# A change to a kernel

A Trainium2 kernel in raw Bass. Each change is traced through the code before it is run; then its result is given, and at the end why.

## The inputs

From the reference program:

~~~python
kernel_name = 'mk_vit_tower_d2_tok_img256_r4_8f6474'
~~~

The reference program's inputs, by name, type and shape:

~~~text
x: float32 [128, 1, 64, 1000]
L0_tok_weight: float32 [1600, 64]
L0_tok_bias: float32 [64]
L0_attn_Wq: float32 [64, 64]
L0_attn_Wk: float32 [64, 64]
L0_attn_Wv: float32 [64, 64]
L0_attn_Wo: float32 [64, 64]
L0_ffn_router_w1: float32 [64, 32]
L0_ffn_router_b1: float32 [32]
L0_ffn_router_w2: float32 [32, 6]
L0_ffn_router_b2: float32 [6]
L0_ffn_expert_w1: float32 [6, 64, 64]
L0_ffn_expert_b1: float32 [6, 64]
L0_ffn_expert_w2: float32 [6, 64, 64]
L0_ffn_expert_b2: float32 [6, 64]
L0_ffn_expert_w3: float32 [6, 64, 64]
L0_ffn_expert_b3: float32 [6, 64]
L1_attn_Wq_comp: float32 [64, 64]
L1_attn_Wkv_comp: float32 [64, 64]
L1_attn_Wqc: float32 [64, 48]
L1_attn_Wqr: float32 [64, 16]
L1_attn_Wkc: float32 [64, 48]
L1_attn_Wkr: float32 [64, 16]
L1_attn_Wv: float32 [64, 64]
L1_ffn_router_w: float32 [8, 64]
L1_ffn_w1: float32 [8, 64, 64]
L1_ffn_b1: float32 [8, 64]
L1_ffn_w2: float32 [8, 64, 64]
L1_ffn_b2: float32 [8, 64]
~~~

## The kernel

This version passes the check below. Parts that the changes do not touch are left out, as marked.

~~~python
from contextlib import ExitStack
import concourse.bass as bass
import numpy as np
from concourse import mybir
F32 = mybir.dt.float32
F32R = mybir.dt.float32r
BF16 = mybir.dt.bfloat16
ALU = mybir.AluOpType
ACT = mybir.ActivationFunctionType
AX_X = mybir.AxisListType.X
B = 128
R = 64
T = 1000
PW, SW = 25, 12
L = (T - PW) // SW + 1
D = 64
G = 8
NG = B // G
NPAIR = G // 2
HALF = NPAIR * L
E0, E1 = 6, 8
EP = 8
RH = 32
ROPE0 = 48
EPS = 1e-5
BIG = 1e30
CP = 32
NR = 3 * CP
# ... lines 29 to 35 stand in the diff
    l = np.arange(L)
    count = np.maximum(l, 1).astype(np.float32)
    relu_mask = (l[:, None] <= l[None, :]).astype(np.float32) / count[None, :]
    causal_bias = np.where(l[None, :] <= l[:, None], 0.0, -BIG).astype(np.float32)
    half = (D - ROPE0) // 2
    theta = (np.float32(1.0) / np.power(np.float32(10000.0), np.arange(half, dtype=np.float32) / np.float32(half))).astype(np.float32)
    angle = (np.arange(L, dtype=np.float32)[:, None] * theta[None, :]).astype(np.float32)
    cos, sin = np.cos(angle).astype(np.float32), np.sin(angle).astype(np.float32)
    rope = np.zeros((2, 2, 2, D - ROPE0, L), np.float32)
    place = np.zeros((2, 2, 2, D - ROPE0, 2, D), np.float32)
    for r in range(D - ROPE0):
        rope[:, 0, :, r], rope[:, 1, :, r] = cos[:, r // 2], sin[:, r // 2]
        for s in (0, 1):
            place[:, 0, s, r, s, ROPE0 + r] = 1.0
            place[:, 1, s, r, s, ROPE0 + r + 1 - 2 * (r % 2)] = 1.0 - 2.0 * (r % 2)
    out = {
        "c_ident": np.eye(128, dtype=np.float32),
        "c_relu_mask": relu_mask,
        "c_causal_bias": causal_bias,
        "c_rope": rope.reshape(128, L),
        "c_place": place.reshape(128, 128),
    }
    for tag, E in (("0", E0), ("1", E1)):
        sel = np.zeros((2, 2, CP, E // 2, 2, D), np.float32)
        part = np.zeros((3, CP, 3), np.float32)
        for i in range(3):
            part[i, :, i] = 1.0
            for e in range(E):
                sel[0, 0, EP * i + e, e // 2, e % 2, :] = 1.0
                sel[1, 0, EP * i + e, e // 2, (e + (E == E0)) % 2, :] = 1.0
        out["c_sel" + tag] = sel.reshape(4 * CP, E // 2 * 2 * D)
        out["c_part" + tag] = part.reshape(NR, 3)
        out["c_first" + tag] = np.tile((E - np.arange(E)).astype(np.float32), (L, 1))
    return out
def in_groups(step, first=0):
    for g in range(first, NG):
        step(g)
def exists(g):
    return 0 <= g < NG
def wait(eng, sem, value):
    if value > 0:
        eng.wait_ge(sem, value)
def go(program, stops=-1):
    while stops and next(program, program) is not program:
        stops -= 1
class Chain:
    def __init__(self, eng, sem):
        self.eng, self.sem, self.k = eng, sem, 0
    def mark(self, ins):
        ins.then_inc(self.sem, 1)
        self.k += 1
    def settle(self):
        if self.k:
            self.eng.wait_ge(self.sem, self.k)
    def __call__(self, ins):
        self.mark(ins)
        self.settle()
class Tiles:
    pass
def slots(t, g):
    return t[:, g * G:g * G + G, :]
def slot(t, g, b):
    return t[:, g * G + b, :]
def column(t, g, b):
    return t[:, g * G + b:g * G + b + 1]
def build(nc, A, out):
    with ExitStack() as ctx:
        def sb(name, shape, dt=F32):
            return ctx.enter_context(nc.sbuf_tensor(name, shape, dt))
        psum = ctx.enter_context(nc.psum_tensor("bank", [128, 8, 512], F32))
        banks = [psum[:, i, :] for i in range(8)]
        h = sb("h", [L, B, D])
        stats = sb("stats", [L, B, 6])
        mean = sb("mean", [L, B])
        rstd = sb("rstd", [L, B])
        tmp = sb("tmp", [L, 3, B])
        centred = sb("centred", [L, G, D])
        ident = sb("ident", [128, 128])
        ident16 = sb("ident16", [128, 128], BF16)
        def sem(name):
            return ctx.enter_context(nc.semaphore(name))
        attn = [relu_weights(nc, A, sb, sem, ident), rope_weights(nc, A, sb, sem, ident)]
        moe = [moe_weights(nc, A, sb, sem, layer) for layer in (0, 1)]
        shared = (h, stats, mean, rstd, tmp, centred)
# ... lines 120 to 135 stand in the diff
            def _(sp):
                P.sync(sp)
                N.sync(sp)
            @block.gpsimd
            def _(pool):
                for stage in (P, R, M, S, N):
                    stage.gpsimd(pool)
            @block.scalar
            def _(act):
                p, r, m, s, n = (stage.scalar(act) for stage in (P, R, M, S, N))
                go(p, NU - 1)
                go(r, 1)
                go(p)
                go(r, NG - 4)
                for f in range(4):
                    go(r, 1)
                    go(m, 1)
                go(m, 1)
                go(s, 1)
                go(m)
                go(s, 2 * (NG - 3) + 1)
                for f in range(3):
                    go(n, 1)
                    go(s, 2)
                go(n, 1)
                go(s)
                go(n)
            @block.tensor
            def _(pe):
                p, r, m, s, n = (stage.tensor(pe) for stage in (P, R, M, S, N))
                go(p, NU - 1)
                for _ in range(3):
                    go(p, 1)
                    go(r, 1)
                go(p)
                go(r, 3 * (NG - 4))
                for f in range(4):
                    go(r, 1)
                    if f:
                        go(m, 1)
# ... lines 176 to 201 left out
            def _(dve):
                p, r, m, s, n = (stage.vector(dve) for stage in (P, R, M, S, N))
# ... lines 204 to 230 left out
def zeroed_tiles(sb, sem):
    Z = Tiles()
    Z.v = [sb(f"v{p}", [128, NPAIR * 2 * D]) for p in range(4)]
    Z.pt = [sb(f"pt{p}", [128, G, L]) for p in (0, 1)]
    Z.cp = sb("cp", [L, 2 * G, 3, CP], BF16)
    Z.ct = [sb(f"ct{p}", [128, G, L], BF16) for p in (0, 1)]
    Z.rh = sb("rh", [2 * RH + 1, HALF])
    Z.pool_cleared, Z.dve_cleared = sem("z_pool_cleared"), sem("z_dve_cleared")
    return Z
def stage_patches(nc, A, stack, new_sem, banks, h, stats, ident, ident16, attn, moe, following):
    def sb(name, shape, dt=F32):
        return stack.enter_context(nc.sbuf_tensor(name, shape, dt))
    def sem(name):
        return new_sem(name)
# ... lines 245 to 262 left out
    def sync(sp):
# ... lines 264 to 273 left out
        for W in moe:
            W.load(sp)
    def gpsimd(pool):
        for W in (*attn, *moe):
            W.clear(pool)
        for f in range(AHEAD):
            following.normalise(pool, f)
    def scalar(act):
        for s in (0, 1):
            act.dma_start(weight[s * R:(s + 1) * R, :, :], w).then_inc(weights, 16)
        for s in (0, 1):
            act.dma_start(bias[s * D:(s + 1) * D, :], b1).then_inc(consts, 16)
        act.dma_start(ident[:], A["c_ident"]).then_inc(consts, 16)
        act.wait_ge(consts, 3 * 16)
        for u in range(NU):
# ... lines 289 to 297 left out
    def tensor(pe):
        pe.wait_ge(weights, 2 * 16)
        def turn(u):
# ... lines 301 to 304 left out
            for s in (0, 1):
                pe.wait_ge(activated, 2 * u + 1 + s)
                for j in range(NPAIR):
                    mm = pe.transpose(turn_bank[s][0:L, 128 * j:128 * j + 128], fm[u % 2][s][:, L * j:L * j + L], ident[:])
            mm.then_inc(turned, 1)
        def window(u, c, s, t, j0, j1):
            m = c // SW
            return pe.matmul(sum_bank[u % 2][s][t * D:(t + 1) * D, L * j0:L * j1], weight[s * R:(s + 1) * R, c, :],
                             cols[u % 2][s * R:(s + 1) * R, c % SW, 2 * j0 + t:2 * j1:2, m:m + L],
                             start=(c == 0), stop=(c == PW - 1))
        for u in range(NU):
# ... lines 316 to 322 left out
            else:
# ... lines 324 to 326 left out
                for c in range(PW):
                    if u == NU - 1 and c == 9:
                        turn(u - 1)
                    if u == NU - 1 and c in (13, 18):
                        yield
                    for s in (0, 1):
                        for t in (0, 1):
                            mm = window(u, c, s, t, 0, NPAIR)
            mm.then_inc(summed, 1)
            if 1 <= u < NU - 1:
                turn(u - 1)
            if u in MULTIPLY_IN:
                k = MULTIPLY_IN.index(u)
                for i in (0, 1):
                    attn[i].multiply(pe, k, banks[6 + i])
            yield
        turn(NU - 1)
    def vector(dve):
        scale = following.scale(dve, 0)
        def part(g, q):
            u, k = g // 2, NPAIR * (g % 2) + 2 * q
            dve.wait_ge(loaded[g % 3][q], g // 3 * 16 + 16)
            if u >= 2:
                dve.wait_ge(summed, u - 1)
            src, dst = image[g % 3][:, 2 * q:2 * q + 2, :], cols[u % 2][:, :, k:k + 2, :]
            dve.tensor_copy(dst[:, :, :, 0:NBLOCK - 1], src[:, :, 0:(NBLOCK - 1) * SW].rearrange("p k (m c) -> p c k m", c=SW))
            dve.tensor_copy(dst[:, 0, :, NBLOCK - 1:NBLOCK], src[:, :, (NBLOCK - 1) * SW:(NBLOCK - 1) * SW + 1]).then_inc(parted, 1)
        def store(u):
            dve.wait_ge(turned, u + 1)
            for s in (0, 1):
                ins = dve.tensor_copy(h[:, UNIT * u + s:UNIT * u + UNIT:2, :], turn_bank[s][0:L, :].rearrange("p (b d) -> p b d", d=D))
            ins.then_inc(stored, 1)
        def statistics(g):
            dve.wait_ge(stored, g // 2 + 1)
            for b in range(G):
                ins = dve.bn_stats(slot(stats, g, b), slot(h, g, b))
            ins.then_inc(following.counted, 1)
        for i in range(4):
            part(i // 2, i % 2)
        dve.wait_ge(consts, 3 * 16)
        dve.tensor_copy(ident16[:], ident[:]).then_inc(own, 1)
        for u in range(NU):
# ... lines 369 to 377 stand in the diff
                statistics(2 * u - 1)
            if u in MULTIPLY_IN:
                k = MULTIPLY_IN.index(u)
                for i in (0, 1):
                    attn[i].put(dve, k, banks[6 + i])
            if u in SCALE_IN:
                go(scale, 3)
        go(following.scale(dve, 1))
        yield
        store(NU - 1)
        yield
        statistics(NG - 2)
    P = Tiles()
    P.sync, P.gpsimd, P.scalar, P.tensor, P.vector = sync, gpsimd, scalar, tensor, vector
    P.parted, P.activated, P.stored = parted, activated, stored
    return P
class LayerNorm:
    def __init__(self, sem, name, shared, xn, halves, previous, ends):
        self.h, self.stats, self.mean, self.rstd, self.tmp, self.centred = shared
        self.xn = xn
        self.halves = halves
        self.previous = previous
        self.ends = ends
        self.counted = sem(name + "_counted")
        self.own, self.scaled = sem(name + "_own"), sem(name + "_scaled")
        self.shifted, self.normed = sem(name + "_shifted"), sem(name + "_normed")
        self.k = 0
    def mark(self, ins):
        self.k += 1
        ins.then_inc(self.own, 1)
    def link(self, dve, ins):
        self.mark(ins)
        dve.wait_ge(self.own, self.k)
    def scale(self, dve, part):
        first, end = ((0,) + self.ends)[part:part + 2]
        cols = slice(G * first, G * end)
        even, odd = self.stats[:, cols, 1], self.stats[:, cols, 4]
        var, d, q = (self.tmp[:, i, cols] for i in range(3))
        n, bits = D // 2, mybir.dt.int32
        dve.wait_ge(self.counted, end)
        if self.previous is not None:
            dve.wait_ge(self.previous.normed, end)
        self.mark(dve.scalar_tensor_tensor(q, self.stats[:, cols, 2], EPS * D, self.stats[:, cols, 5], ALU.add, ALU.add))
        self.link(dve, dve.tensor_tensor(d, even, odd, ALU.subtract))
        yield
        self.mark(dve.scalar_tensor_tensor(self.mean[:, cols], d, -0.5, even, ALU.mult, ALU.add))
        self.link(dve, dve.scalar_tensor_tensor(var, d, float(n * n) / D / D, d, ALU.mult, ALU.mult))
        self.link(dve, dve.scalar_tensor_tensor(var, q, 1.0 / D, var, ALU.mult, ALU.add))
        yield
        self.link(dve, dve.tensor_scalar(d.bitcast(bits), var.bitcast(bits), 1, None, ALU.arith_shift_right))
        self.link(dve, dve.tensor_scalar(d.bitcast(bits), d.bitcast(bits), -1, 0x5F3759DF, ALU.mult, ALU.add))
        yield
        self.link(dve, dve.tensor_tensor(q, d, d, ALU.mult))
        self.link(dve, dve.tensor_tensor(q, q, var, ALU.mult))
        yield
        self.link(dve, dve.scalar_tensor_tensor(q, q, -10.0 / 3, q, ALU.add, ALU.mult))
        self.link(dve, dve.scalar_tensor_tensor(d, q, 5.0, d, ALU.add, ALU.mult))
        yield
        self.link(dve, dve.tensor_tensor(q, d, d, ALU.mult))
        self.link(dve, dve.scalar_tensor_tensor(q, q, -0.5 * 0.375 ** 3, var, ALU.mult, ALU.mult))
        dve.scalar_tensor_tensor(self.rstd[:, cols], q, 1.5 * 0.375, d, ALU.add, ALU.mult).then_inc(self.scaled, 1)
    def count(self, dve, g):
        for b in range(G):
            ins = dve.bn_stats(slot(self.stats, g, b), slot(self.h, g, b))
        ins.then_inc(self.counted, 1)
    def rows(self, g):
        return self.xn[g % 3][:].rearrange("p (b d) -> p b d", d=D)
# ... lines 445 to 456 left out
def relu_weights(nc, A, sb, sem, ident):
    W = Tiles()
    raw = sb("ra_raw", [D, 4, D])
    wo_t = sb("ra_wo_t", [D, D])
    W.qk = sb("ra_w_qk", [128, 128])
    W.vo = sb("ra_w_vo", [128, 128])
    W.mask = sb("ra_mask", [L, L])
# ... lines 464 to 471 left out
    def multiply(pe, k, bank):
        if k == 0:
# ... lines 474 to 476 left out
            pe.transpose(bank[0:D, 3 * D:4 * D], raw[:, 3, :], ident[0:D, 0:D]).then_inc(in_bank, 1)
# ... lines 478 to 490 left out
    W.clear, W.load, W.multiply, W.put = clear, load, multiply, place
    W.placed, W.n_placed = placed, 5
    return W
def rope_weights(nc, A, sb, sem, ident):
    W = Tiles()
# ... lines 496 to 498 left out
    W.w = sb("sa_w", [128, 4, 128])
    W.place = sb("sa_place", [128, 128])
    W.rope = sb("sa_rope", [128, L])
    W.bias = sb("sa_bias", [L, L])
# ... lines 503 to 516 left out
    def multiply(pe, k, bank):
        if k == 0:
            pe.wait_ge(loaded, 10 * 16)
            for i in (0, 1):
                mm = pe.transpose(bank[0:D, D * i:D * i + D], comp[:, i, :], ident[0:D, 0:D])
# ... lines 522 to 542 left out
    W.clear, W.load, W.multiply, W.put = clear, load, multiply, place
    W.placed, W.n_placed = placed, 15
    return W
def stage_relu_attention(nc, stack, new_sem, psum, h, stats, ident, weights, mine, following, Z, before):
    def sb(name, shape, dt=F32):
        return stack.enter_context(nc.sbuf_tensor(name, shape, dt))
    def sem(name):
        return new_sem("ra_" + name)
    xt = [sb(f"ra_xt{p}", [128, HALF]) for p in (0, 1)]
    q = [sb(f"ra_q{p}", [128, HALF]) for p in (0, 1)]
    W = weights[0]
    x_bank, q_bank, v_bank, o_bank = psum[:, 0, :], psum[:, 1, :], psum[:, 6, :], [psum[:, 7, :], psum[:, 5, :]]
    s_bank = psum[0:L, 2:4, :].rearrange("p s (j c) -> p (s j) c", c=128)[:, :, 0:L]
    normed = mine.normed
    v, pt = Z.v, Z.pt
# ... lines 558 to 567 left out
    def gpsimd(pool):
        pool.wait_ge(before.parted, 4 * NU)
        for t in (*v, *Z.ct, Z.cp, Z.rh):
            pool.memset(t[:], 0.0).then_inc(Z.pool_cleared, 1)
        pool.wait_ge(Z.pool_cleared, 8)
        pool.memset(Z.rh[2 * RH:2 * RH + 1, :], 1.0).then_inc(Z.pool_cleared, 1)
        pool.wait_ge(Z.pool_cleared, 9)
        def step(f):
            wait(pool, x_turned, f - 2)
            mine.normalise(pool, f)
        in_groups(step, AHEAD)
        pool.wait_ge(normed, NG)
        for f in range(AHEAD):
            following.normalise(pool, f)
    def scalar(act):
# ... lines 583 to 585 left out
        def copy_qv(g):
# ... lines 587 to 591 left out
            if g == 0:
                act.wait_ge(Z.pool_cleared, 4)
# ... lines 594 to 606 left out
    def tensor(pe):
        def turn(g):
            pe.wait_ge(normed, g + 1)
            wait(pe, x_ready, g)
            if g == 0:
                pe.wait_ge(before.activated, 2 * NU - 2)
            for j in range(NPAIR):
                mm = pe.transpose(x_bank[:, L * j:L * j + L], mine.rows(g)[:, 2 * j:2 * j + 2, :], ident[0:L, 0:L])
# ... lines 615 to 629 left out
        def mix(g):
# ... lines 631 to 633 left out
            if g == 1:
                pe.wait_ge(before.stored, NU)
# ... lines 636 to 644 left out
        def score(g):
            pe.wait_ge(q_ready, g + 1)
            if g == 0:
                pe.wait_ge(before.activated, 2 * NU)
# ... lines 649 to 655 left out
        for g in range(NG):
            score(g)
            yield
            if exists(g + 2):
                turn(g + 2)
            if exists(g + 1):
                project(g + 1)
            yield
            if exists(g - 1):
                mix(g - 1)
            yield
        mix(NG - 1)
    def vector(dve):
        scale_mine, scale_next = mine.scale(dve, 2), following.scale(dve, 0)
        for i, t in enumerate(pt):
            dve.memset(t[:], 0.0).then_inc(Z.dve_cleared, 1)
        dve.wait_ge(Z.dve_cleared, 2)
        yield
        def add(g):
            dve.wait_ge(mixed, g + 1)
            dve.tensor_tensor(slots(h, g), o_bank[g % 2][0:L, :].rearrange("p (b d) -> p b d", d=D), slots(h, g), ALU.add).then_inc(added, 1)
        def statistics(g):
            dve.wait_ge(added, g + 1)
            for b in range(G):
                ins = dve.bn_stats(slot(stats, g, b), slot(h, g, b))
            ins.then_inc(following.counted, 1)
        def weigh(g):
            dve.wait_ge(scored, g + 1)
            wait(dve, mixed, g - 1)
            dve.scalar_tensor_tensor(
                pt[g % 2][0:L], s_bank, 0.0, W.mask[:].unsqueeze(1).broadcast_to([L, G, L]), ALU.max, ALU.mult).then_inc(weighed, 1)
        for g in range(NG):
            weigh(g)
            yield
            if exists(g - 2):
                statistics(g - 2)
            if exists(g - 1):
                add(g - 1)
            if g == 0:
# ... lines 695 to 701 stand in the diff
        add(NG - 1)
    R = Tiles()
    R.gpsimd, R.scalar, R.tensor, R.vector = gpsimd, scalar, tensor, vector
    R.added = added
    return R
def stage_rope_attention(nc, stack, new_sem, psum, h, stats, ident, W, mine, following, Z, before):
    def sb(name, shape, dt=F32):
        return stack.enter_context(nc.sbuf_tensor(name, shape, dt))
    def sem(name):
        return new_sem("sa_" + name)
    w, rope, bias = W.w, W.rope, W.bias
    xt = [sb(f"sa_xt{p}", [128, HALF]) for p in (0, 1)]
    turned = sb("sa_turned", [128, NPAIR, L])
    qk = [sb(f"sa_qk{p}", [128, 2, HALF]) for p in (0, 1)]
    masked = [sb(f"sa_masked{p}", [L, G, L]) for p in (0, 1)]
    top = sb("sa_top", [L, G])
    low = [sb(f"sa_low{p}", [L, G]) for p in (0, 1)]
    prob = [sb(f"sa_prob{p}", [L, G, L]) for p in (0, 1)]
    total = [sb(f"sa_total{p}", [L, G]) for p in (0, 1)]
    share = sb("sa_share", [L, G])
    mixed_sb = sb("sa_mixed", [L, G, D])
    unused = sb("sa_unused", [L, 1])
    xo_bank, rv_bank = psum[:, 0, :], psum[:, 1, :]
    qk_bank, p_bank = psum[:, 2:4, 0:HALF], psum[0:L, 4:6, 0:HALF]
    s_bank = psum[0:L, 6:8, :].rearrange("p s (j c) -> p (s j) c", c=128)[:, :, 0:L]
    normed = mine.normed
    v, pt = Z.v, Z.pt
    x_turned = sem("x_turned")
    x_ready = sem("x_ready")
    r_done = sem("r_done")
    r_turned = sem("r_turned")
    qk_done = sem("qk_done")
    qk_ready = sem("qk_ready")
    v_done = sem("v_done")
    v_ready = sem("v_ready")
    scored = sem("scored")
    biased = sem("biased")
    topped = sem("topped")
    shifted = sem("shifted")
# ... lines 741 to 744 left out
    shared = sem("shared")
# ... lines 746 to 748 left out
    S = Tiles()
    def gpsimd(pool):
        def step(f):
            wait(pool, x_turned, f - 2)
            mine.normalise(pool, f)
        in_groups(step, AHEAD)
        pool.wait_ge(normed, NG)
        for f in range(AHEAD):
            following.normalise(pool, f)
    def scalar(act):
# ... lines 759 to 773 left out
        def raise_(g):
            act.wait_ge(shifted, g + 1)
            wait(act, p_turned, g - 1)
            wait(act, shared, g - 1)
            for b in range(G):
                act.activation(prob[g % 2][:, b, :], masked[g % 2][:, b, :], ACT.Exp, bias=low[g % 2][:, b:b + 1], scale=SCALE,
# ... lines 780 to 801 left out
    def tensor(pe):
        def turn(g):
# ... lines 804 to 806 left out
            for j in range(NPAIR):
                mm = pe.transpose(xo_bank[:, L * j:L * j + L], mine.rows(g)[:, 2 * j:2 * j + 2, :], ident[0:L, 0:L])
# ... lines 809 to 837 left out
        def turn_p(g):
            wait(pe, p_ready, g)
            pe.wait_ge(raised, G * g + G)
            if g == 0:
                pe.wait_ge(before.added, NG)
            for b in range(G):
                mm = pe.transpose(p_bank[:, b // NPAIR, L * (b % NPAIR):L * (b % NPAIR) + L], prob[g % 2][:, b, :], ident[0:L, 0:L])
# ... lines 845 to 848 left out
        def mix(g):
# ... lines 850 to 852 left out
            if g + 5 > NG:
                pe.wait_ge(S.behind.x_ready, 1)
# ... lines 855 to 883 left out
                project(g + 2)
            if exists(g - 1):
                mix(g - 1)
            if exists(g + 2):
                place(g + 2)
                project_v(g + 2)
            yield
        turn_p(NG - 1)
        yield
        mix(NG - 1)
    def vector(dve):
        def rope_parts(g):
            dve.wait_ge(r_done, g + 1)
            wait(dve, qk_done, g)
            dve.tensor_tensor(turned[:], rv_bank[:, 0:HALF].rearrange("p (j l) -> p j l", l=L),
                              rope[:].unsqueeze(1).broadcast_to([128, NPAIR, L]), ALU.mult).then_inc(r_turned, 1)
        def mask(g):
            dve.wait_ge(scored, g + 1)
            wait(dve, raised, G * g - G)
            dve.tensor_tensor(masked[g % 2][:], s_bank, bias[:].unsqueeze(1).broadcast_to([L, G, L]), ALU.add).then_inc(biased, 1)
            dve.wait_ge(biased, g + 1)
            dve.tensor_reduce(top[:], masked[g % 2][:], AX_X, ALU.max).then_inc(topped, 1)
            dve.wait_ge(topped, g + 1)
            dve.tensor_scalar(low[g % 2][:], top[:], -SCALE, None, ALU.mult).then_inc(shifted, 1)
        def add(g):
            dve.wait_ge(raised, G * g + G)
            dve.reciprocal(share[:], total[g % 2][:]).then_inc(shared, 1)
            dve.wait_ge(shared, g + 1)
            dve.wait_ge(mixed, g + 1)
            dve.tensor_tensor(mixed_sb[:], xo_bank[0:L, :].rearrange("p (b d) -> p b d", d=D),
                              share[:].unsqueeze(2).broadcast_to([L, G, D]), ALU.mult).then_inc(scaled, 1)
            dve.wait_ge(scaled, g + 1)
            dve.tensor_tensor(slots(h, g), mixed_sb[:], slots(h, g), ALU.add).then_inc(added, 1)
        def copy_p(g):
            dve.wait_ge(p_turned, g + 1)
            wait(dve, mixed, g - 1)
            dve.tensor_copy(pt[g % 2][0:L], p_bank.rearrange("p c (b l) -> p c b l", l=L)).then_inc(p_ready, 1)
        def statistics(g):
            dve.wait_ge(added, g + 1)
# ... lines 923 to 929 stand in the diff
        for g in range(NG):
            if exists(g + 1):
                mask(g)
            if g == NG - 2:
                mask(NG - 1)
            yield
            if g == NG - 1:
                copy_p(NG - 2)
                yield
            if exists(g + 2):
                rope_parts(g + 2)
            if 2 <= g < NG - 2:
                statistics(g - 2)
            if exists(g - 1):
# ... lines 944 to 951 stand in the diff
        add(NG - 1)
    S.gpsimd, S.scalar, S.tensor, S.vector = gpsimd, scalar, tensor, vector
    S.qk_ready, S.v_ready, S.biased, S.scaled, S.added = qk_ready, v_ready, biased, scaled, added
    return S
def moe_weights(nc, A, sb, sem, layer):
    last = layer == 1
    E = E1 if last else E0
    NP = E // 2
    tag = f"m{layer}_"
    W = Tiles()
    W.w1 = sb(tag + "w1", [128, E, D])
    W.b1 = sb(tag + "b1", [128, NP])
    S = 1 if last else 2
    RC = 2 * EP if last else 2 * RH
    W.wr = sb(tag + "wr", [128, RC])
    W.wo = sb(tag + "wo", [128, S, NP, D])
    W.bo_raw, W.bo_rest = sb(tag + "bo_raw", [NR, D]), sb(tag + "bo_rest", [NR, D])
    W.bo_part = sb(tag + "bo_part", [NR, D], BF16)
    W.bo_sum = sb(tag + "bo_sum", [NR, D])
    W.bo = sb(tag + "bo", [128, D], BF16)
    W.part = sb(tag + "part", [NR, 3])
    W.sel_raw = sb(tag + "sel_raw", [128, NP * 128])
    W.sel = sb(tag + "sel", [128, NP * 128], BF16)
    W.first = sb(tag + "first", [L, E])
    if not last:
        W.w2 = sb(tag + "w2", [128, NP, D])
        W.b2 = sb(tag + "b2", [128, 2, NP])
        W.br1 = sb(tag + "br1", [2 * RH, 1])
        W.wr2 = sb(tag + "wr2", [2 * RH + 1, 2 * EP])
    W.loaded, W.cleared, W.prepared = sem(tag + "loaded"), sem(tag + "cleared"), sem(tag + "prepared")
    zeroed = (W.wr, W.bo_raw, W.bo) + (() if last else (W.wr2,))
    W.n_loads = 0
    def clear(pool):
        for i, t in enumerate(zeroed):
            pool.memset(t[:], 0.0).then_inc(W.cleared, 1)
            pool.wait_ge(W.cleared, i + 1)
    def load(eng):
        def get(dst, src):
            W.n_loads += 1
            eng.dma_start(dst, src).then_inc(W.loaded, 16)
        w_in, b_in = A["L1_ffn_w1" if last else "L0_ffn_expert_w1"], A["L1_ffn_b1" if last else "L0_ffn_expert_b1"]
        w_out, b_out = A["L1_ffn_w2" if last else "L0_ffn_expert_w3"], A["L1_ffn_b2" if last else "L0_ffn_expert_b3"]
        eng.wait_ge(W.cleared, len(zeroed))
        with nc.allow_non_contiguous_dma(reason="small biases"):
            for s in (0, 1):
                get(W.w1[s * D:(s + 1) * D, :, :], w_in.rearrange("e d h -> d e h"))
                get(W.b1[s * D:(s + 1) * D, :], b_in.rearrange("(k e) h -> e h k", e=2)[s])
                for i in range(S):
                    get(W.wo[s * D:(s + 1) * D, i, :, :], w_out.rearrange("(k e) h d -> e h k d", e=2)[(s + i) % 2])
            for r in range(3):
                for i in range(3):
                    get(W.bo_raw[r * CP + i * EP:r * CP + i * EP + E, :], b_out)
            get(W.part[:], A[f"c_part{layer}"])
            get(W.sel_raw[:], A[f"c_sel{layer}"])
            get(W.first[:], A[f"c_first{layer}"])
            for s in (0, 1):
                if last:
                    get(W.wr[s * D:(s + 1) * D, s * EP:s * EP + E], A["L1_ffn_router_w"].rearrange("e d -> d e"))
                else:
                    get(W.wr[s * D:(s + 1) * D, s * RH:(s + 1) * RH], A["L0_ffn_router_w1"])
                    for i in (0, 1):
                        get(W.b2[s * D:(s + 1) * D, i, :], A["L0_ffn_expert_b2"].rearrange("(k e) h -> e h k", e=2)[(s + i) % 2])
                    get(W.w2[s * D:(s + 1) * D, :, :], A["L0_ffn_expert_w2"].rearrange("(k e) h f -> e h k f", e=2)[s])
                    get(W.br1[s * RH:(s + 1) * RH, :], A["L0_ffn_router_b1"].rearrange("(r a) -> r a", a=1))
                    get(W.wr2[s * RH:(s + 1) * RH, s * EP:s * EP + E], A["L0_ffn_router_w2"])
                    get(W.wr2[2 * RH:2 * RH + 1, s * EP:s * EP + E], A["L0_ffn_router_b2"].rearrange("(a e) -> a e", a=1))
    def prepare(dve):
        done = 0
        def link(ins):
            nonlocal done
            done += 1
            ins.then_inc(W.prepared, 1)
# ... lines 1024 to 1029 stand in the diff
            if j == 0:
                link(dve.tensor_scalar(W.bo_sum[:], W.bo_part[:], W.part[:, j:j + 1], None, ALU.mult))
            else:
# ... lines 1033 to 1043 stand in the diff
    LAST = NP - 1
    FRONT = 4
    if last:
# ... lines 1047 to 1060 stand in the diff
    def sb(name, shape, dt=F32):
        return stack.enter_context(nc.sbuf_tensor(f"m{layer}_{name}", shape, dt))
    def sem(name):
        return new_sem(f"m{layer}_{name}")
    xt = [sb(f"xt{p}", [128, HALF]) for p in range(FRONT + 2)]
    h1 = [sb(f"h1_{n}", [128, 2, HALF]) for n in range(RING)]
    h2 = None if last else [sb(f"h2_{n}", [128, 2, HALF]) for n in range(RING)]
    hm = [sb(f"hm{k}", [128, 2, HALF]) for k in range(NP)]
    osb = sb("osb", [128, HALF])
    unused = sb("unused", [L, 1])
    lg = [sb(f"lg{p}", [L, 2 * G, E]) for p in (0, 1)]
    top = sb("top", [L, 2, G])
    ev, idx = sb("ev", [L, 2 * G, E]), sb("idx", [L, 2 * G, E])
    s1, s2 = sb("s1", [L, 2 * G, E]), sb("s2", [L, 2 * G, E])
    cw, rest = sb("cw", [L, 2 * G, E]), sb("rest", [L, 2 * G, E])
    small = sb("small", [L, 8, 2 * G])
    fin = [sb(f"fin{p}", [L, G, D]) for p in (0, 1)] if last else None
    if last:
        back, front, h1_bank, cb_bank = psum[:, 0, :], psum[:, 1, :], psum[:, 2:4, 0:HALF], psum[:, 6:8, 0:HALF]
        o_banks = [psum[:, 4, 0:HALF], psum[:, 5, 0:HALF]]
    else:
        h1_bank, cb_bank, h2_bank = psum[:, 0:2, 0:HALF], psum[:, 2:4, 0:HALF], psum[:, 6:8, 0:HALF]
        front = back = psum[:, 4, :]
        o_bank = psum[:, 5, :]
    normed = mine.normed
    prepared = W.prepared
    def turn_bank(f):
        return psum[:, (0, 2, 3, 2, 0)[f], :] if last and f <= FRONT else front
    cp, ct, rh = Z.cp, Z.ct, Z.rh
    x_turned = sem("x_turned")
    x_ready = sem("x_ready")
    r_done = sem("r_done")
    r_ready = sem("r_ready")
    routed = sem("routed")
    lg_read = sem("lg_read")
    exp_a, exp_in, exp_b = sem("exp_a"), sem("exp_in"), sem("exp_b")
    cp_ready = sem("cp_ready")
    c_turned = sem("c_turned")
    c_ready = sem("c_ready")
    h1_done, h1_ready = sem("h1_done"), sem("h1_ready")
# ... lines 1101 to 1120 left out
    def gpsimd(pool):
        def step(f):
            wait(pool, x_turned, f - 2)
            if last and f > FRONT + 1:
                pool.wait_ge(hm_ready, NP * (f - FRONT - 2) + 1)
            mine.normalise(pool, f)
        in_groups(step, AHEAD)
        if following is not None:
            pool.wait_ge(normed, NG)
            for f in range(AHEAD):
                following.normalise(pool, f)
    def scalar(act):
        def copy_x(f):
# ... lines 1134 to 1136 left out
            else:
                wait(act, h1_done, (f - FRONT - 1) * NP)
            act.activation(xt[f % len(xt)][:], turn_bank(f)[:, 0:HALF], ACT.Copy).then_inc(x_ready, 1)
        def router_hidden(f):
            if f == 0:
                act.wait_ge(Z.pool_cleared, 9)
# ... lines 1143 to 1148 left out
        def weight_of_second(n):
            act.wait_ge(exp_in, n + 1)
            if last:
                act.activation(small[:, 3, :], small[:, 2, :], ACT.Tanh, scale=-0.5).then_inc(exp_b, 1)
# ... lines 1153 to 1159 left out
        def hidden1(g, k):
            n = g * NP + k
# ... lines 1162 to 1164 left out
        def hidden2(g, k):
            n = g * NP + k
# ... lines 1167 to 1193 left out
        for g in range(NG):
            f = g + FRONT
            for k in range(NP):
# ... lines 1197 to 1225 left out
    def tensor(pe):
        def turn(f):
            pe.wait_ge(normed, f + 1)
            if last and f <= FRONT:
                if f in (0, FRONT):
                    pe.wait_ge(before.scaled, NG if f else NG - 4)
                elif f < 3:
                    pe.wait_ge(before.qk_ready, NG)
# ... lines 1234 to 1239 left out
            for j in range(NPAIR):
                mm = pe.transpose(turn_bank(f)[:, L * j:L * j + L], mine.rows(f)[:, 2 * j:2 * j + 2, :], ident[0:L, 0:L])
# ... lines 1242 to 1256 left out
        def turn_combine(g):
# ... lines 1258 to 1264 left out
            for b in range(G):
                mm = pe.transpose(back[0:NR, b * L // 2:(b + 1) * L // 2].bitcast(BF16),
                                  cp[:, G * (g % 2) + b].rearrange("p i c -> p (i c)"), ident16[0:L, 0:L])
            mm.then_inc(c_turned, 1)
        def layer1(g, k):
            n = g * NP + k
# ... lines 1271 to 1276 left out
        def spread(g, k):
            n = g * NP + k
# ... lines 1279 to 1286 left out
        def layer2(g, k):
            n = g * NP + k
# ... lines 1289 to 1295 left out
        def sum_pair(g, k):
            pe.wait_ge(hm_ready, g * NP + k + 1)
            if k == 0:
                wait(pe, o_ready, g)
                if g == 0 and not last:
                    pe.wait_ge(before.added, NG)
# ... lines 1302 to 1320 left out
        def turn_output(g):
# ... lines 1322 to 1328 left out
            for j in range(NPAIR):
                mm = pe.transpose(back[0:L, 128 * j:128 * j + 128], osb[:, L * j:L * j + L], ident[:])
            mm.then_inc(o_turned, 1)
        pe.wait_ge(prepared, W.n_prepared)
        if last:
# ... lines 1334 to 1337 left out
            pe.wait_ge(before.v_ready, NG)
# ... lines 1339 to 1365 left out
        def step0(g):
            f = g + FRONT
            for k in range(NP):
# ... lines 1369 to 1373 left out
                if (g, k) == (0, 0):
                    pe.wait_ge(before.added, NG - 1)
# ... lines 1376 to 1393 left out
        def step1(g):
            f = g + FRONT
            for k in range(NP):
# ... lines 1397 to 1400 left out
                if (g, k) == (0, 0):
                    pe.wait_ge(x_ready, FRONT + 1)
                    pe.wait_ge(before.biased, NG)
# ... lines 1404 to 1429 left out
    def vector(dve):
# ... lines 1431 to 1443 left out
        def route(n, k):
# ... lines 1445 to 1486 left out
                ch.mark(dve.tensor_tensor(s1[:], s1[:], wide(small[:, 6, :]), ALU.mult))
                ch(dve.tensor_tensor(s2[:], s2[:], wide(small[:, 7, :]), ALU.mult))
                ch.mark(dve.tensor_tensor(cw[:], s1[:], s2[:], ALU.add))
            if k >= 5:
                i = k - 5
                if n == 0:
                    dve.wait_ge(Z.pool_cleared, 7)
                wait(dve, c_turned, 2 * n)
                at = slice(i * EP, i * EP + E)
                ins = dve.tensor_copy(cp[:, :, :, at], (cw if i == 0 else rest)[:].unsqueeze(2).broadcast_to([L, 2 * G, 3, E]))
                if i == 2:
                    ins.then_inc(cp_ready, 1)
                else:
                    ch(ins)
                    ch.mark(dve.tensor_tensor(rest[:], (rest if i else cw)[:], cp[:, :, 0, at], ALU.subtract))
        def weigh(g, k):
            n = g * NP + k
            dve.wait_ge(cb_done, n + 1)
            dve.wait_ge(h1_ready if last else h2_ready, n + 1)
            wait(dve, o_pairs, n + 1 - NP)
            src = h1 if last else h2
            dve.tensor_tensor(hm[k][:], cb_bank, src[n % RING][:], ALU.mult).then_inc(hm_ready, 1)
        def output(g):
            dve.wait_ge(o_done, g + 1)
            wait(dve, o_turned, g)
            dve.tensor_tensor(osb[:], o_banks[0], xt[g % len(xt)][:], ALU.add).then_inc(o_even, 1)
            dve.wait_ge(o_even, g + 1)
            dve.tensor_tensor(osb[:], o_banks[1], osb[:], ALU.add).then_inc(o_ready, 1)
        def residual(g):
            dve.wait_ge(o_turned, g + 1)
            if last and g >= 2:
                dve.wait_ge(sent[g % 2], g // 2 * 16)
            dst = fin[g % 2][:] if last else slots(h, g)
            dve.tensor_tensor(dst, back[0:L, :].rearrange("p (b d) -> p b d", d=D), slots(h, g), ALU.add).then_inc(added, 1)
        def statistics(g):
            dve.wait_ge(added, g + 1)
            for b in range(G):
                ins = dve.bn_stats(slot(stats, g, b), slot(h, g, b))
            ins.then_inc(following.counted, 1)
# ... lines 1526 to 1531 stand in the diff
        yield
        take_logits(1)
# ... lines 1534 to 1550 stand in the diff
            yield
            take_logits(2)
            yield
            route(0, 1)
            yield
            route(0, 2)
            take_logits(3)
            for k in range(3, 8):
                route(0, k)
        def step(g):
            f = g + FRONT
            for k in range(NP):
                if k == 1 and last and exists(g - 1):
                    output(g - 1)
                if k == (2 if last else 1) and exists(f):
                    take_logits(f)
                if k == 2 and exists(g - 1) and last:
                    residual(g - 1)
                for r in (FIRST_ROUTE if g == 0 else ROUTE).get((g % 2, k), ()):
                    if exists(2 * pair_of(g, r)):
                        route(pair_of(g, r), r)
                if not last and g % 2 == 1 and k and exists(g - 4 + k):
# ... lines 1573 to 1578 stand in the diff
                    go(scale_next[part], pieces.get((g, k), 0))
                weigh(g, k)
                if (g, k) in COUNT:
                    count(COUNT[g, k])
        in_groups(step)
        if last:
            output(NG - 1)
        else:
            statistics(NG - 2)
            yield
        residual(NG - 1)
    M = Tiles()
    M.sync, M.gpsimd, M.scalar, M.tensor, M.vector = sync, gpsimd, scalar, tensor, vector
    M.added, M.x_ready = added, x_ready
    return M
_INS = [
    "x", "L0_tok_weight", "L0_tok_bias", "L0_attn_Wq", "L0_attn_Wk", "L0_attn_Wv", "L0_attn_Wo",
    "L0_ffn_router_w1", "L0_ffn_router_b1", "L0_ffn_router_w2", "L0_ffn_router_b2",
    "L0_ffn_expert_w1", "L0_ffn_expert_b1", "L0_ffn_expert_w2", "L0_ffn_expert_b2", "L0_ffn_expert_w3", "L0_ffn_expert_b3",
    "L1_attn_Wq_comp", "L1_attn_Wkv_comp", "L1_attn_Wqc", "L1_attn_Wqr", "L1_attn_Wkc", "L1_attn_Wkr", "L1_attn_Wv",
    "L1_ffn_router_w", "L1_ffn_w1", "L1_ffn_b1", "L1_ffn_w2", "L1_ffn_b2",
]
def kernel(**inputs):
    import concourse.bacc as _bacc
    from concourse.bass_utils import run_bass_kernel_spmd as _run
    nc = _bacc.Bacc("TRN2", target_bir_lowering=False, num_devices=1)
    arrays, A = {}, {}
    for name in _INS:
        a = np.ascontiguousarray(inputs[name])
        arrays[f"in_{name}_dram"] = a
        A[name] = nc.dram_tensor(f"in_{name}_dram", a.shape, mybir.dt.from_np(a.dtype), kind="ExternalInput").ap()
    for name, a in constants().items():
        arrays[f"{name}_dram"] = np.ascontiguousarray(a)
        A[name] = nc.dram_tensor(f"{name}_dram", a.shape, mybir.dt.from_np(a.dtype), kind="ExternalInput").ap()
    out = nc.dram_tensor("out_0_dram", (B, L, D), F32, kind="ExternalOutput").ap()
    build(nc, A, out)
    r = _run(nc, [arrays], core_ids=[0])
    return r.results[0]["out_0_dram"]
~~~

## The check

Each version is built for the chip and then run in the instruction-level simulator with its race detector on. The run must end, and the outputs must be finite and agree with the reference within bounds. A version can fail by a data race, a semaphore race, a deadlock, NaN or inf, wrong values, a read of memory that it has not written, or a refusal by the build. The simulator fills memory that was never written with NaN and refuses most reads of bytes that still belong to an earlier tile.

## Change 1, to the kernel above

~~~diff
--- before.py
+++ after.py
@@ -29,7 +29,7 @@
 UNIT = 16
 NU = B // UNIT
 NBLOCK = L + (PW - 1) // SW
-MULTIPLY_IN, SCALE_IN = (2, 3), (5, 6)
+MULTIPLY_IN, SCALE_IN = (2, 3), (4, 5)
 RING = 3
 AHEAD = 3
 def constants():
@@ -120,16 +120,16 @@
         xn = [[sb(f"xn{i}{p}", [L, G * D]) for p in range(3)] for i in (0, 1)]
         norm = []
         for i in range(4):
-            norm.append(LayerNorm(sem, f"ln{i}", shared, xn[i % 2], i % 2 == 0, norm[-1] if i else None, (NG // 2, 3 * NG // 4, NG)))
+            norm.append(LayerNorm(sem, f"ln{i}", shared, xn[i % 2], i % 2 == 0, norm[-1] if i else None, (7 if i == 1 else NG // 2, 3 * NG // 4, NG)))
         with ExitStack() as inner:
             P = stage_patches(nc, A, inner, sem, banks, h, stats, ident, ident16, attn, moe, norm[0])
         Z = zeroed_tiles(sb, sem)
         R = stage_relu_attention(nc, ctx, sem, psum, h, stats, ident, attn, norm[0], norm[1], Z, P)
         with ExitStack() as inner:
-            M = stage_moe(nc, inner, sem, psum, h, stats, ident, ident16, 0, moe[0], norm[1], norm[2], Z, R, None)
+            M = stage_moe(nc, inner, sem, psum, h, stats, ident, ident16, 0, moe[0], norm[1], norm[2], Z, R, None, moe[1])
             S = stage_rope_attention(nc, inner, sem, psum, h, stats, ident, attn[1], norm[2], norm[3], Z, M)
         with ExitStack() as inner:
-            N = stage_moe(nc, inner, sem, psum, h, stats, ident, ident16, 1, moe[1], norm[3], None, Z, S, out)
+            N = stage_moe(nc, inner, sem, psum, h, stats, ident, ident16, 1, moe[1], norm[3], None, Z, S, out, None)
         S.behind = N
         with nc.Block() as block:
             @block.sync
@@ -369,9 +369,8 @@
             if u + 1 < NU:
                 for i in range(4):
                     part(2 * u + 2 + i // 2, i % 2)
-            if u == NU - 1:
-                for W in moe:
-                    W.prepare(dve)
+            if u == NU - 2:
+                go(moe[0].prepare(dve))
             if u >= 1:
                 store(u - 1)
                 statistics(2 * u - 2)
@@ -695,7 +694,7 @@
                 mine.count(dve, NG - 1)
             if 2 <= g <= 7:
                 go(scale_mine, 1)
-            if 9 <= g <= 11:
+            if 8 <= g <= 10:
                 go(scale_next, 2)
             yield
         statistics(NG - 2)
@@ -923,7 +922,7 @@
             for b in range(G):
                 ins = dve.bn_stats(slot(stats, g, b), slot(h, g, b))
             ins.then_inc(following.counted, 1)
-        scale_mine, scale_next = mine.scale(dve, 2), following.scale(dve, 0)
+        scale_mine, scale_last, scale_next = mine.scale(dve, 1), mine.scale(dve, 2), following.scale(dve, 0)
         rope_parts(0)
         yield
         rope_parts(1)
@@ -944,8 +943,10 @@
                 add(g - 1)
             if g == 0:
                 mine.count(dve, NG - 1)
-            if 1 <= g <= 6:
-                go(scale_mine, 1)
+            if 1 <= g <= 3:
+                go(scale_mine, 2)
+            if 4 <= g <= 7:
+                go(scale_last, 2 if g < 6 else 1)
             if 9 <= g <= 11:
                 go(scale_next, 2)
             yield
@@ -1024,6 +1025,7 @@
             dve.wait_ge(W.prepared, done)
         dve.wait_ge(W.loaded, W.n_loads * 16)
         link(dve.tensor_copy(W.sel[:], W.sel_raw[:]))
+        yield
         for j in range(3):
             src = W.bo_raw if j == 0 else W.bo_rest
             link(dve.tensor_copy(W.bo_part[:], src[:]))
@@ -1033,11 +1035,12 @@
                 link(dve.scalar_tensor_tensor(W.bo_sum[:], W.bo_part[:], W.part[:, j:j + 1], W.bo_sum[:], ALU.mult, ALU.add))
             if j < 2:
                 link(dve.tensor_tensor(W.bo_rest[:], src[:], W.bo_part[:], ALU.subtract))
+                yield
         link(dve.tensor_copy(W.bo[0:NR, :], W.bo_sum[:]))
     W.clear, W.load, W.prepare = clear, load, prepare
     W.n_prepared = 10
     return W
-def stage_moe(nc, stack, new_sem, psum, h, stats, ident, ident16, layer, W, mine, following, Z, before, out):
+def stage_moe(nc, stack, new_sem, psum, h, stats, ident, ident16, layer, W, mine, following, Z, before, out, later):
     last = layer == 1
     E = E1 if last else E0
     NP = E // 2
@@ -1047,14 +1050,15 @@
         ROUTE = {(0, 0): (1,), (0, 1): (2,), (0, 3): (3, 4), (1, 0): (5,), (1, 1): (6, 7), (1, 3): (0,)}
         FIRST_ROUTE = {(0, 0): (0,), (0, 1): (1, 2), (0, 3): (3, 4)}
         COMBINE, SECOND = 3, (0, 1)
-        SCALE_MINE, SCALE_NEXT = ({(0, 2): 2, (1, 2): 2, (2, 2): 2}, {(3, 2): 2, (4, 3): 2, (5, 2): 2}), ()
-        COUNT = {(0, 3): NG - 2, (2, 3): NG - 1}
+        SCALE_MINE, SCALE_NEXT = ({(0, 2): 3, (0, 3): 3}, {(1, 1): 1, (2, 3): 1, (3, 1): 1, (4, 3): 1, (5, 1): 1, (6, 3): 1}), ()
+        COUNT, PREPARE = {}, ()
     else:
         ROUTE = {(0, 0): (0, 1), (0, 1): (2,), (0, 2): (3, 4), (1, 0): (5, 6), (1, 1): (7,)}
         FIRST_ROUTE = ROUTE
         COMBINE, SECOND = 2, (0, 1)
-        SCALE_MINE = {(g, k): 1 for g in (1, 2) for k in range(NP)}, {(g, k): 1 for g in (4, 5) for k in range(NP)}
-        SCALE_NEXT = {(g, k): 1 for g in (10, 11, 12) for k in (0, 1)}, {(g, k): 1 for g in (NG - 2, NG - 1) for k in range(NP)}
+        SCALE_MINE = {(1, 0): 2, (1, 1): 1, (1, 2): 3}, {(3, 0): 2, (5, 0): 2, (7, 0): 2}
+        SCALE_NEXT = {(11, 0): 2, (11, 2): 1, (13, 0): 2, (13, 2): 1}, {}
+        PREPARE = ((5, 2), (7, 2), (9, 0), (9, 2))
         COUNT = {(0, LAST): NG - 1}
     def pair_of(g, r):
         return g // 2 + 2 if last and r == 0 and g else (g + 2) // 2 if g % 2 == 0 else (g + 1) // 2
@@ -1526,6 +1530,7 @@
         def count(g):
             dve.wait_ge(before.added, g + 1)
             mine.count(dve, g)
+        prepare = None if last else later.prepare(dve)
         scale_mine = [mine.scale(dve, part) for part in (1, 2)]
         scale_next = [] if last else [following.scale(dve, part) for part in (0, 1)]
         take_logits(0)
@@ -1534,17 +1539,19 @@
         if last:
             route(0, 0)
             route(0, 1)
+            count(NG - 4)
             take_logits(2)
             yield
             route(0, 2)
+            count(NG - 3)
             take_logits(3)
             route(0, 3)
             route(0, 4)
+            count(NG - 2)
             yield
             for k in range(5, 8):
                 route(0, k)
-            count(NG - 4)
-            count(NG - 3)
+            count(NG - 1)
         else:
             yield
             route(0, 0)
@@ -1573,6 +1580,8 @@
                     statistics(g - 4 + k)
                 if k == 1 and exists(g - 1) and not last:
                     residual(g - 1)
+                if (g, k) in PREPARE:
+                    go(prepare, 1)
                 for part, pieces in enumerate(SCALE_MINE):
                     go(scale_mine[part], pieces.get((g, k), 0))
                 for part, pieces in enumerate(SCALE_NEXT):
~~~

### Trace

**Step 1. The diff in order.**
- `SCALE_IN` becomes (4, 5): the first scale part of `norm[0]` runs one unit earlier.
- `ends` of `norm[1]` becomes (7, 12, 16); the other three norms keep (8, 12, 16). This touches `mean`, `rstd`, `tmp`, `stats` columns and `scaled`.
- `stage_moe` gains `later`: `moe[1]` for M, `None` for N.
- P.vector prepares only `moe[0]`, at u = 6 instead of both at u = 7.
- R.vector runs `scale_next` at g = 8..10.
- S.vector runs part 1 at g = 1..3 and part 2 at g = 4..7.
- `prepare` becomes a generator.
- The tables `SCALE_MINE`, `SCALE_NEXT`, `COUNT` and `PREPARE` change.
- N's prologue takes all four `count` calls, for groups 12..15.
- M steps `prepare` in its loop.

**Step 2. How many pieces are in each generator?** `scale` has five `yield`s, so six `next` calls finish it. `go(x, n)` makes n calls, and `go(x, 0)` makes none. The sums are:
- P: 3 + 3 = 6.
- R next: 2·3 = 6.
- M part 1: 2+1+3 = 6. M part 2: 2·3 = 6. M next part 0: 2+1+2+1 = 6. M next part 1: `{}`, never run there.
- S part 1: 2·3 = 6. S part 2: 2+2+1+1 = 6.
- N part 1: 3+3 = 6. N part 2: six ones.

`norm[2]` part 1 leaves M and is run once, in S, by `mine.scale(dve, 1)`. Each norm still runs parts 0, 1, 2 in order, so `scaled` climbs 1, 2, 3 as before.

**Step 3. P at u = 4.** The loop issues `statistics(2u - 2)` and `statistics(2u - 1)`, so after u = 4 groups 0..7 are counted. `dve.wait_ge(self.counted, end)` with end = 8 is then met by instructions issued earlier on the same queue. Part 1 after the loop needs 12, and 14 are counted by then.

**Step 4. Preparing at u = 6.** `dve.wait_ge(W.loaded, W.n_loads * 16)` stalls DVE until SP has loaded. Could SP be waiting for a later DVE instruction? At u = 6 `part` for groups 14 and 15 has already been issued, as it precedes the new lines. The expert load itself waits on `W.cleared`, which Pool raises at the head of P.gpsimd. SP's middle lines are left out, but its image reuse can only need `part` calls, and all of them are issued. `n_loads` is a trace-time total from the sync function, which comes first in the block. No cycle shows.

**Step 5. `prepare` as a generator.** There are three `yield`s (after `sel`, and for j = 0 and 1), hence four pieces. `PREPARE` has four entries, (5,2), (7,2), (9,0), (9,2); M has NP = 3, so k = 2 exists. The links are 1 for `sel`, 3 for `bo_part`, 3 for `bo_sum`, 2 for `bo_rest` and 1 for `bo`: 10 = `n_prepared`. Every link waits on its own count, so chained DVE reads stay ordered across pieces, whatever else lies between; the Trainium skill's VectorE page says that a same-engine read after write needs such a wait. N's PE opens with `pe.wait_ge(prepared, W.n_prepared)`. DVE has passed `W.loaded` in M before N reads `W.first`. The tiles come from the outer `sb`, so no stack reuse covers them.

**Step 6. `norm[1]` with end 7.** In R at g = 8, `statistics(g - 2)` counts group 6, so 7 groups are counted, exactly the wait. `self.previous.normed >= 7` protects `mean` and `rstd` columns 0..55; group 7 is already needed by `weigh(8)`'s predecessors, so Pool has got there. At g = 9 `statistics(7)` writes stats columns 56..63 between scale pieces; part 0 reads only up to 55. Part 1 now owns 56..95.

Does M meet group 7 before part 1 is done? Part 1 ends at (1,2). M's front is f = g + 4, so group 7 belongs to step 3, and `take_logits(7)` is at (3,1). Counting is complete too: `COUNT` gives group 15 at (0,2), before (1,0). The body of `normalise` is left out; the ends are held per object.

**Step 7. M part 2 and `norm[2]` part 0.** Part 2 ends at (7,0), ahead of `weigh(7, 0)`. Group 12 belongs to step 8, and DVE's work up to there asks only for fronts up to 10. Part 0 of `norm[2]` starts at (11,0). `statistics(g - 4 + k)` on odd g has counted 0..7 by (9,2), so `counted >= 8` holds.

It ends at (13,2), later than before. Could PE sit in S's `turn(0)` while DVE still needs M work for (13,2)? S writes `xo_bank`, bank 0, which is half of M's `h1_bank`, so that transpose belongs after M's last `layer1`. With `RING` = 3 and `h1[n % 3]`, that layer1 (n = 47) lies past the work behind `weigh` at n = 40, or (13,1). DVE then reaches (13,2) without needing S. The exact PE waits are left out, but the printed banks and rings give no cycle.

**Step 8. S's parts.** Part 1 needs 12 counted; M counts up to 14. It ends at g = 3, and group 8 is needed by a front a few steps ahead of g; DVE itself asks only for `rope_parts(g + 2)` = group 5. With two `xt` buffers the front cannot be five ahead. Part 2 needs 16; `mine.count(dve, NG - 1)` at g = 0 supplies it. It ends at g = 7 for group 12, the same distance. `tmp` columns are disjoint between parts, and `own` is a running count per norm.

**Step 9. N's counts.** `count(g)` waits `before.added >= g + 1`, and the adds of S are on the same DVE queue. If a prologue segment were issued before the matching S `add`, DVE would wait for itself. The segments are:
- `count(12)` after the first `yield`.
- `count(13)` and `count(14)` after the second.
- `count(15)` after the third.

The last segment runs to the end with no `yield`, and previously contained `count(15)` at (2,3); so all of S was issued before it, and `count(15)` there is safe. For `count(14)` the segment must follow `add(14)`, issued at g = 15 just before S's last `yield`, with `add(15)` after. The DVE interleaving (lines 204 to 230) is left out, so this cannot be closed from print. The staggering 12 / 13, 14 / 15 fits segments placed after g = 13, after g = 15, and after S.

**Step 10. N's scales.** Part 1 at (0,2) needs 12 counted and ends at (0,3); group 8 comes at step 4. Part 2 starts at (1,1) with 16 counted, and ends at (6,3), before group 12's step 8. The emptied `COUNT` leaves no group uncounted: S counts 0..11 and the prologue 12..15.

**Step 11. Weighing.** No certain fault appears. Counts, pieces, columns and semaphore totals all agree. The riskiest new access is `count(NG - 2)` in N's prologue. `dve.wait_ge(before.added, g + 1)` closes its data order; only its place in the unseen DVE schedule could turn it into a hang. The forecast is a pass, with deadlock the main alternative.

Verdict before the run: it passes the check (chance of passing: 77 in 100).

### Result

The version passed the check. It also gave the right result on a Trainium2 chip.

## Why change 1 passed

A near version deadlocked:

~~~text
DeadlockException: Deadlock detected!
simulate(): machine quiescent with 5 timeline(s) still parked — deadlock:
  Core 0: ACT is stuck at I-1617 (EventSemaphore, just before kernel.py:1143): m1_prepared (Sem113) is 9 and must be >= 10. Everything found on this core that adds to it has run; DVE I-8681 (TensorScalarPtr, kernel.py:1035) is the last in program order.
  Core 0: PE is stuck at I-5738 (EventSemaphore, just before kernel.py:1245): m1_prepared (Sem113) is 9 and must be >= 10. Everything found on this core that adds to it has run; DVE I-8681 (TensorScalarPtr, kernel.py:1035) is the last in program order.
[cut]
~~~

From that version to this one:

~~~diff
--- before.py
+++ after.py
@@ -1036,5 +1036,5 @@
             if j < 2:
                 link(dve.tensor_tensor(W.bo_rest[:], src[:], W.bo_part[:], ALU.subtract))
-            yield
+                yield
         link(dve.tensor_copy(W.bo[0:NR, :], W.bo_sum[:]))
     W.clear, W.load, W.prepare = clear, load, prepare
~~~

One place that is easy to break is the split of `prepare`. `moe[1]` is now prepared in M by `go(prepare, 1)`, and `PREPARE = ((5, 2), (7, 2), (9, 0), (9, 2))` gives exactly four calls. The first `yield` follows the `sel` copy. The other stands under `if j < 2:`, so it is met for j = 0 and 1 only. Three yields make four pieces, and the fourth call runs j = 2 and also `link(dve.tensor_copy(W.bo[0:NR, :], W.bo_sum[:]))`. Links per piece are 1, 3, 3 and 3, total 10 = `W.n_prepared`.

In the near version the `yield` stood outside the `if`, so j = 2 also stopped there: four yields, five pieces, four calls. Links reached 1 + 3 + 3 + 2 = 9 and the `W.bo` copy was never issued. The message says the same: `m1_prepared` "is 9 and must be >= 10", and the last adder, DVE I-8681 (TensorScalarPtr), is likely the j = 2 `scalar_tensor_tensor` into `W.bo_sum`. PE and ACT are parked on that semaphore. `moe[0]` did not suffer, because `go(moe[0].prepare(dve))` runs to exhaustion.

The rule comes from the code, and the message confirms it: the calls must exhaust the generator. The near version on a chip: not run.

The trace in hindsight. The forecast was right. Step 5 decided it: three yields, four pieces, four entries, ten links, against PE's wait for `W.n_prepared`.

Step 9 left open where `count(NG - 2)` falls in the DVE schedule, whose lines are left out; the simulated pass shows that this placement does not hang. Step 7's argument about M's last `layer1` and S's `turn(0)`, and step 8's about the front, also leaned on unprinted PE waits; the pass shows no deadlock there either. Step 4 leaned on unseen SP lines in the same way. Step 11 called `count(NG - 2)` the riskiest place; the near version shows that the `prepare` split was as easy to break.

To carry over. When straight-line setup becomes a generator stepped a fixed number of times, count the yields on every loop trip, the last included, and check that the calls reach the final semaphore increment that other engines wait for.
